# A change to a kernel

A Trainium2 kernel in Tile for eight cores. Each change is traced through the code before it is run; then its result is given, and at the end why.

## The inputs

From the reference program:

~~~python
kernel_name = 'mk_vit_tower_postln_d1_tok_img512_r4_fbab72'
~~~

The reference program's inputs, by name, type and shape, before any split over the cores:

~~~text
x: bfloat16 [64, 84, 84, 3]
L0_tok_conv_w: bfloat16 [16, 16, 15, 128]
L0_tok_conv_b: bfloat16 [128]
L0_tok_gamma: bfloat16 [128]
L0_tok_beta: bfloat16 [128]
L0_tok_dense_w: bfloat16 [128, 128]
L0_tok_dense_b: bfloat16 [128]
L0_attn_K1_w: bfloat16 [128, 128]
L0_attn_K1_b: bfloat16 [128]
L0_attn_Q1_w: bfloat16 [128, 128]
L0_attn_K2_w: bfloat16 [128, 128]
L0_attn_K2_b: bfloat16 [128]
L0_attn_Q2_w: bfloat16 [128, 128]
L0_attn_V_w: bfloat16 [128, 128]
L0_attn_lambda_q1: bfloat16 [8, 1]
L0_attn_lambda_k1: bfloat16 [8, 1]
L0_attn_lambda_q2: bfloat16 [8, 1]
L0_attn_lambda_k2: bfloat16 [8, 1]
L0_attn_gn_w: bfloat16 [128]
L0_attn_gn_b: bfloat16 [128]
L0_attn_out_w: bfloat16 [128, 128]
L0_attn_out_b: bfloat16 [128]
L0_ffn_gfc1_w: bfloat16 [128, 128]
L0_ffn_gfc1_b: bfloat16 [128]
L0_ffn_gfc2_w: bfloat16 [8, 128]
L0_ffn_gfc2_b: bfloat16 [8]
L0_ffn_W1: bfloat16 [512, 128]
L0_ffn_b1: bfloat16 [512]
L0_ffn_W2: bfloat16 [128, 512]
L0_ffn_b2: bfloat16 [128]
L0_ffn_ln_g: bfloat16 [128]
L0_ffn_ln_b: bfloat16 [128]
L0_ffn_tv_W1: bfloat16 [8, 512, 128]
L0_ffn_tv_b1: bfloat16 [8, 512]
L0_ffn_tv_W2: bfloat16 [8, 128, 512]
L0_ffn_tv_b2: bfloat16 [8, 128]
L0_ffn_tv_ln_g: bfloat16 [8, 128]
L0_ffn_tv_ln_b: bfloat16 [8, 128]
~~~

## The kernel

This version passes the check below. Parts that the changes do not touch are left out, as marked.

~~~python
import contextlib
import concourse.bass as bass
from concourse import mybir
from concourse.libnrt import PhysicalAddress
from concourse.replica_groups import logical_to_physical_core_id
from concourse.kernels.custom_comms.operand import get_peer_info
BF = mybir.dt.bfloat16
F32 = mybir.dt.float32
ACT = mybir.ActivationFunctionType
ALU = mybir.AluOpType
AX = mybir.AxisListType
def input_shard_spec():
    c8 = ("core_a", "core_b", "hbm")
    return {"x": (c8, None, None, None), "L0_ffn_tv_W1": (c8, None, None), "L0_ffn_tv_W2": (c8, None, None)}
def _t(h):
    return h[tuple(slice(None) for _ in h.shape)]
def _d(h, offset, dims):
    return bass.AP(_t(h).tensor, offset, [list(d) for d in dims])
def kernel(tc, ins, outs):
    nc = tc.nc
    I = lambda n: ins[n]
    out = outs[0]
    with tc.sbuf_pool(name="sb", bufs=1) as sb, tc.psum_pool(name="ps", bufs=1) as ps:
        ncnt = [0]
        def S(shape, dt, name):
            return sb.tile(shape, dt, name=name)
        def PB(bank, shape, dt, name):
            ncnt[0] += 1
            return ps.tile(shape, dt, name=f"{name}_{ncnt[0]}", offset=2048 * bank)
        def after(*ins):
            es = contextlib.ExitStack()
            for i in ins:
                es.enter_context(tc.issue_after(i.ins))
            return es
        nc.scalar.preload_act_table_set("natural_log_exp_and_others")
        xt = S([40, 5 + 18 * 252], BF, "xt")
        onesq = S([128, 512], BF, "onesq")
# ... lines 38 to 50 left out
        SL = {2: 0, 3: 1, 4: 2, 0: 3}
# ... lines 52 to 57 left out
        ident = S([128, 128], BF, "ident")
        nc.gpsimd.memset(ident[:], 1.0)
        nc.gpsimd.affine_select(out=ident[:], in_=ident[:], compare_op=ALU.is_equal, fill=0.0, base=0,
                                pattern=[[-1, 128]], channel_multiplier=1)
        PBASE = 56
        pm = S([128, 336], BF, "pm")
        nc.vector.memset(pm[:], 0.0)
        nc.vector.tensor_copy(
            pm[:, PBASE:PBASE + 144].rearrange("p (a b) -> p a b", a=8)[:, :, 0:16],
            ident[:].rearrange("p (a b) -> p a b", a=8),
        )
        zt = S([128, 8, 32], BF, "zt")
        qt = S([128, 2, 8, 32], BF, "qt")
        vbd = S([128, 8, 2, 4, 16], BF, "vbd")
        nc.vector.memset(zt[:], 0.0)
        nc.vector.memset(qt[:], 0.0)
        nc.vector.memset(vbd[:], 0.0)
        zer = S([128, 128], BF, "zer")
        nc.vector.memset(zer[:], 0.0)
        cbc = S([128, 1], BF, "cbc")
        nc.gpsimd.dma_start(out=cbc[:], in_=_d(I("L0_tok_conv_b"), 0, [[1, 128], [1, 1]]))
        vec = S([8, 128], BF, "vec")
        for i, n in enumerate(["L0_tok_dense_b", "L0_attn_out_b", "L0_tok_conv_b", "L0_tok_gamma", "L0_tok_beta",
                               "L0_attn_gn_w", "L0_attn_gn_b", "L0_ffn_gfc1_b"]):
            nc.gpsimd.dma_start(out=vec[i:i + 1, :], in_=_d(I(n), 0, [[128, 1], [1, 128]]))
        wn = S([128, 8, 128], BF, "wn")
        wnames = ["L0_attn_Q1_w", "L0_attn_Q2_w", "L0_attn_K1_w", "L0_attn_K2_w", "L0_attn_V_w", "L0_attn_out_w", "L0_ffn_gfc1_w"]
        dw = S([128, 128], BF, "dw")
        nc.sync.dma_start(out=dw[:], in_=_t(I("L0_tok_dense_w")))
        for i, n in enumerate(wnames):
            nc.sync.dma_start(out=wn[:, i, :], in_=_t(I(n)))
        nc.sync.dma_start(out=wn[0:8, 7, :], in_=_t(I("L0_ffn_gfc2_w")))
        w1n = S([128, 2, 4, 128], BF, "w1n")
        w2n = S([128, 2, 512], BF, "w2n")
        nc.sync.dma_start(out=w1n[:, 0, :, :], in_=_d(I("L0_ffn_tv_W1"), 0, [[512, 128], [1, 512]]))
        nc.sync.dma_start(out=w2n[:, 0, :], in_=_d(I("L0_ffn_tv_W2"), 0, [[512, 128], [1, 512]]))
        nc.sync.dma_start(out=w1n[:, 1, :, :], in_=_d(I("L0_ffn_W1"), 0, [[512, 128], [1, 512]]))
        nc.sync.dma_start(out=w2n[:, 1, :], in_=_t(I("L0_ffn_W2")))
        cen = S([128, 128], BF, "cen")
        nc.gpsimd.tensor_scalar_add(cen[:], ident[:], -1.0 / 128.0)
        lamr = S([1, 4, 8], BF, "lamr")
        for i, n in enumerate(["L0_attn_lambda_q1", "L0_attn_lambda_q2", "L0_attn_lambda_k1", "L0_attn_lambda_k2"]):
# ... lines 100 to 103 left out
        nc.gpsimd.dma_start(out=gb2c[:], in_=_d(I("L0_ffn_gfc2_b"), 0, [[1, 8], [1, 1]]))
        lmul = S([1, 2, 8], F32, "lmul")
        nc.gpsimd.tensor_mul(lmul[:], lamr[:, 0:2, :], lamr[:, 2:4, :])
        sel = S([16, 4, 128], BF, "sel")
        nc.gpsimd.memset(sel[:], 0.0)
        nc.gpsimd.tensor_scalar_mul(sel[:].rearrange("r g (a k) -> r g a k", a=4)[:, :, :, 0:25],
                                    bass.AP(ident[:].tensor, 0, [[ident[:].ap[0][0], 16], [1, 4], [4, 4], [0, 25]]), -1.0)
        tvb1 = S([128, 512], BF, "tvb1")
        tvb2 = S([9, 128], BF, "tvb2")
# ... lines 113 to 124 left out
        onef = S([1, 128], F32, "onef")
        xb = xt[:].ap[0][0]
        nc.vector.tensor_copy(xq[:], bass.AP(xt[:].tensor, 2 + 48, [[xb, 40], [252, 18], [1, 54]]))
        for j in (0, 3, 4, 2):
            d_ = xqc[:, SL[j], 0:972].rearrange("p (c r x) -> p c r x", c=3, r=18)
            s_ = bass.AP(xt[:].tensor, 2 + 48 * j, [[xb, 40], [1, 3], [252, 18], [3, 18]])
            if j == 0:
                nc.vector.tensor_copy(d_, s_)
                dv_p = nc.vector.memset(d_[:, :, :, 0:1], 0.0)
            elif j == 2:
                with after(dv_p):
                    nc.vector.tensor_copy(d_[:, 0:2], bass.AP(s_.tensor, s_.offset, [[xb, 40], [1, 2], [252, 18], [3, 18]]))
                nc.scalar.activation(d_[:, 2], bass.AP(s_.tensor, s_.offset + 2, [[xb, 40], [252, 18], [3, 18]]), ACT.Copy)
            else:
                nc.scalar.activation(d_, s_, ACT.Copy)
        nc.vector.memset(tvb1[:], 0.0)
        nc.vector.memset(tvb2c[:], 0.0)
# ... lines 142 to 149 left out
        def xtr(j, t):
            g, c = divmod(t, 3)
            r, n = R0[g] + 1, GR[g]
            m = 18 * n
            if j == 1:
                src = bass.AP(xq[:].tensor, r * 54 + c, [[xq[:].ap[0][0], 40], [3, m]])
            else:
                m = 128
                k = c * 324 + r * 18
                src = xqc[:, SL[j], k:k + 128]
            bk, tt = (0, t) if t < 5 else (1, t - 5)
            return nc.tensor.transpose(xp[0:m, bk, tt * 200 + j * 40:tt * 200 + j * 40 + 40], src, ident[0:40, 0:40])
        SH = [(0, 0), (0, -1), (0, 1), (-1, 0), (1, 0)]
        fp = [PB(4 + g, [128, 384], F32, "fp") for g in range(3)]
        we = [S([128, 384], BF, f"we{g}") for g in range(3)]
        M = [128, 128, 72]
        P0 = [0, 8, 5]
        WS = [wc[:, 0], wc[:, 1], wb[:]]
        pe_x = []
        def fold(g, i0, i1):
            k = 96 if g == 2 else 128
            for i in range(i0, i1):
                a, b = SH[i]
                off = PBASE + (R0[g] - P0[g] - a) * 18 - 1 - b
                pe_x[:] = [nc.tensor.matmul(fp[g][0:M[g], :], pm[0:k, off:off + M[g]], WS[g][:, i, :], start=(i == 0), stop=(i == 4))]
# ... lines 175 to 179 left out
        dv_xk = nc.vector.tensor_copy(xka[0:126, 0:5, :], xp[0:126, 0, 0:1000].rearrange("p (t c) -> p t c", t=5))
        nc.scalar.activation(xkb[0:126, 0:1, :], xp[0:126, 1, 0:200].rearrange("p (t c) -> p t c", t=1), ACT.Copy)
        nc.scalar.activation(xkb[0:72, 1:4, :], xp[0:72, 1, 200:800].rearrange("p (t c) -> p t c", t=3), ACT.Copy)
        with after(dv_xk):
            nc.vector.memset(mrow[:], 0.0)
# ... lines 185 to 193 left out
        for g in range(3):
            with after(*pe_x):
                fold(g, 0, 5)
            if g == 1:
                dv_w1 = nc.vector.tensor_copy(we[g][0:M[g]], fp[g][0:M[g]])
            else:
                nc.scalar.activation(we[g][0:M[g]], fp[g][0:M[g]], ACT.Copy)
        with after(dv_w1):
            nc.vector.memset(gx[:], 1.0)
            for i, (ce, cb) in enumerate([(0.030029296875, 0.76171875), (0.03 - 0.030029296875, 0.76 - 0.76171875)]):
                nc.vector.memset(coef[:, i], ce)
            nc.vector.memset(onef[:], 1.0)
        pq = []
        def P(f, *a, **k):
            with after(*pq):
                pq[:] = [f(*a, **k)]
            return pq[0]
        MM, TR = nc.tensor.matmul, nc.tensor.transpose
        cp = PB(3, [128, 512], F32, "cp")
        yp = PB(7, [128, 200], F32, "yp")
        wp = PB(2, [128, 8, 128], BF, "wp")
        wpk = PB(1, [128, 2, 128], BF, "wpk")
        wqk = S([128, 2, 8, 2, 16], BF, "wqk")
        def wqk_copy(u):
            nc.vector.tensor_copy(wqk[:, u].rearrange("p h m d -> p m h d"), (wp, wpk)[u][:, 0:2, :].rearrange("p m (h d) -> p m h d", h=8))
        for t in range(9):
            g, c = divmod(t, 3)
            K = 18 * GR[g]
            xk = xka[0:K, t, :] if t < 5 else xkb[0:K, t - 5, :]
            P(MM, yp[:], we[g][0:K, c * 128:c * 128 + 128], xk, start=(t == 0), stop=(t == 8))
            if t == 5:
                for i in range(2):
                    P(TR, wp[:, i, :], wn[:, i, :], ident[:])
                wqk_copy(0)
        yb = S([128, 8, 25], BF, "yb")
        ypv = yp[:].rearrange("p (j i b) -> p b i j", j=5, i=5)
        ybv = yb[:].rearrange("p b (i j) -> p b i j", i=5)
        dv_y = nc.vector.tensor_add(ybv, ypv, bass.AP(cbc[:].tensor, 0, [[cbc[:].ap[0][0], 128], [0, 8], [0, 5], [0, 5]]))
        P(MM, cp[:, 272:280], vec[:], ident[0:8, 0:8], start=True, stop=True)
        colb = S([128, 8], BF, "colb")
        ac_c = nc.scalar.activation(colb[:], cp[:, 272:280], ACT.Copy)
        cf = S([128, 8], F32, "cf")
        with after(dv_y):
            dv_z = nc.vector.tensor_copy(cf[:], cp[:, 272:280])
        dwp = PB(0, [128, 128], BF, "dwp")
        P(TR, dwp[:], dw[:], ident[:])
        for i in range(2):
            P(TR, wpk[:, i, :], wn[:, 2 + i, :], ident[:])
        with after(dv_z):
            wqk_copy(1)
        dwT = S([128, 128], BF, "dwT")
        with after(ac_c):
            ac_c = nc.scalar.activation(dwT[:], dwp[:], ACT.Copy)
        P(MM, cp[:, 290:291], dw[:], colb[:, 4:5], start=True, stop=True)
        yc = PB(4, [128, 200], F32, "yc")
        P(MM, yc[:], cen[:], yb[:].rearrange("p b s -> p (b s)"), start=True, stop=True)
        zb = S([128, 1], F32, "zb")
        nc.vector.tensor_add(zb[:], cp[:, 290:291], cf[:, 0:1])
        zbb = S([128, 1], BF, "zbb")
        dv_z = nc.vector.tensor_copy(zbb[:], zb[:])
        sq = S([128, 200], BF, "sq")
        with after(ac_c):
            ac_s = nc.scalar.activation(sq[:], yc[:], ACT.Square)
        wcp = PB(1, [128, 512], F32, "wcp")
        P(MM, wcp[:], dwT[:], wqk[:].rearrange("p u h m d -> p (u h m d)"), start=True, stop=True)
        wcq = S([128, 2, 2, 128], BF, "wcq")
        dv_q = []
        for u in range(2):
            with after(dv_z, *dv_q):
                dv_q.append(nc.vector.tensor_scalar_mul(wcq[:, u].rearrange("p g d -> p (g d)"), wcp[:, 256 * u:256 * u + 256], cf[:, 3:4]))
        vp = PB(5, [128, 200], F32, "vp")
        P(MM, vp[:], onesq[:, 0:128], sq[:], start=True, stop=True)
        wd = S([128, 128], BF, "wd")
        with after(ac_s):
            nc.scalar.activation(wd[:], dw[:], ACT.Copy, scale=cf[:, 3:4])
        rs1 = S([128, 200], F32, "rs1")
        nc.scalar.activation(rs1[:], vp[:], ACT.Ln, bias=1e-3, scale=1.0 / 128.0)
        w_ = wqk[:].rearrange("p u h m d -> p (u h m d)")
        for g in range(2):
            P(MM, cp[:, 284 + g:285 + g], w_[:, g * 128:g * 128 + 128], zbb[:], start=True, stop=True)
        for m in range(2):
            P(MM, cp[:, 286 + m:287 + m], mrow[:, m].rearrange("p a b c -> p (a b c)"), onesq[0:1, 0:1], start=True, stop=True)
        HS = [slice(0, 100), slice(100, 200)]
        yn = S([128, 200], BF, "yn")
        for T in (1, 0):
            ac_x = nc.scalar.activation(rs1[:, HS[T]], rs1[:, HS[T]], ACT.Exp, scale=-0.5)
            with after(*dv_q):
                dv_q.append(nc.vector.tensor_mul(yn[:, HS[T]], yc[:, HS[T]], rs1[:, HS[T]]))
        qkc = S([128, 4], F32, "qkc")
        with after(*dv_q):
            dv_k = nc.vector.tensor_copy(qkc[:], cp[:, 284:288])
        for i in (4, 5):
            P(TR, wp[:, i, :], wn[:, i, :], ident[:])
        wrest = S([128, 392], BF, "wrest")
        with after(ac_x):
            ac_w = nc.scalar.activation(wrest[:, 0:256], wp[:, 4:6, :].rearrange("p i d -> p (i d)"), ACT.Copy)
        wv, wo, wg1, wg2 = wrest[:, 0:128], wrest[:, 128:256], wrest[:, 256:384], wrest[:, 384:392]
        for i, (ce, cb) in enumerate([(0.030029296875, 0.76171875), (0.03 - 0.030029296875, 0.76 - 0.76171875)]):
            nc.gpsimd.affine_select(out=coef[:, i], in_=coef[:, i], compare_op=ALU.is_ge, fill=cb, base=7,
                                    pattern=[[0, 128]], channel_multiplier=-1)
        wown = S([128, 8, 128], BF, "wown")
        wbase = S([128, 8, 128], BF, "wbase")
        wall = S([128, 8, 8, 128], BF, "wall")
        def fw_transpose(u, w, bank):
            tw = PB(bank, [128, 4, 128], F32 if w else BF, "tw")
            for ft in range(4):
                if w == 0:
                    P(TR, tw[:, ft, :], w1n[:, u, ft, :], ident[:])
                else:
                    P(MM, tw[:, ft, :], w2n[:, u, :].rearrange("p (f t) -> p t f", t=4)[:, ft, :], cen[:], start=True, stop=True)
            return tw
        tw0 = fw_transpose(0, 0, 5)
        with after(ac_w):
            nc.scalar.activation(wown[:, 0:2], tw0[:, 0:2], ACT.Copy)
        with after(dv_k):
            nc.vector.tensor_copy(wown[:, 2:4], tw0[:, 2:4])
        qk = {1: [PB(0, [128, 2, 100], F32, "qk1"), PB(1, [128, 2, 100], F32, "qk1")], 0: [PB(2, [128, 2, 100], F32, "qk0"), None]}
        qk = {T: [a[:], b[:] if b is not None else cp[:, 0:200].rearrange("p (u s) -> p u s", u=2)] for T, (a, b) in qk.items()}
        for T in (1, 0):
            for u in range(2):
                for g in range(2):
                    P(MM, qk[T][g][:, u, :], wcq[:, u, g, :], yn[:, HS[T]], start=True, stop=True)
        zp = PB(1, [128, 200], F32, "zp")
        def q_evac(T, g):
            o_, i_ = qt[:, g, 4 * T:4 * T + 4, 0:25], qk[T][g][:, 0, :].rearrange("p (b s) -> p b s", b=4)
            if g == 0:
                return nc.vector.tensor_add(o_, i_, bass.AP(qkc[:].tensor, 0, [[qkc[:].ap[0][0], 128], [0, 4], [0, 25]]))
            return nc.scalar.activation(o_, i_, ACT.Identity, bias=qkc[:, 1:2])
        kbd = [S([128, 2, 200], BF, f"kbd{g}") for g in range(2)]
        def k_evac_v(T, g, m, n):
            k_, q_ = qk[T][g][:, 1, :], qkc[:]
            return nc.vector.tensor_mul(kbd[g][:, m:m + n, HS[T]],
                                        bass.AP(k_.tensor, k_.offset, [[k_.ap[0][0], 128], [0, n], [1, 100]]),
                                        bass.AP(q_.tensor, 2 + m, [[q_.ap[0][0], 128], [1, n], [0, 100]]))
        def k_evac_a(T, g, m):
            return nc.scalar.activation(kbd[g][:, m, HS[T]], qk[T][g][:, 1, :], ACT.Copy, scale=qkc[:, 2 + m:3 + m])
        q_evac(1, 0)
        k_evac_v(1, 0, 0, 2)
        q_evac(1, 1)
        k_evac_a(1, 1, 0)
        k_evac_a(1, 1, 1)
        k_evac_v(0, 1, 1, 1)
        q_evac(0, 0)
        dv_k = k_evac_v(0, 0, 0, 2)
        q_evac(0, 1)
        ac_q = k_evac_a(0, 1, 0)
        sp = PB(4, [128, 4, 512], F32, "sp")
        def scores(T):
            for i4 in range(4):
                b = T * 4 + i4
                for hg in range(2):
                    for a in range(4):
                        o_ = sp[32 * i4:32 * i4 + 32, a, T * 100 + hg * 50:T * 100 + hg * 50 + 50]
                        P(MM, o_, qt[32 * a:32 * a + 32, hg, b, :], kbd[hg][32 * a:32 * a + 32, :, b * 25:b * 25 + 25],
                          start=True, stop=True, tile_position=(32 * a, 32 * i4))
        st1 = PB(0, [128, 4, 4, 25], F32, "st1")
        def scores_t(hg):
            for m in range(2):
                for i4 in range(4):
                    b = 4 + i4
                    for a in range(4):
                        e = slice(32 * a, 32 * a + 32)
                        P(MM, st1[32 * a:32 * a + 25, hg * 2 + m, i4, :], kbd[hg][e, m, b * 25:b * 25 + 25],
                          qt[e, hg, b, 0:25], start=False, stop=False, tile_position=(32 * a, 32 * a))
        c2 = S([128, 1], BF, "c2")
        sv = [sp[:, :, T * 100:T * 100 + 100].rearrange("p a (g k) -> p a g k", k=25) for T in range(2)]
        mx0 = S([128, 4, 4, 1], F32, "mx0")
        mx1 = S([128, 16], BF, "mx1")
        mxT = S([16, 128], BF, "mxT")
        e0 = S([128, 4, 4, 25], F32, "e0")
        at0 = S([128, 2, 2, 4, 32], BF, "at0")
        nc.vector.memset(at0[:], 0.0)
        att = [S([128, 2, 2, 4, 32], BF, "att0"), S([128, 2, 2, 4, 25], BF, "att1")]
        scores(1)
        P(MM, zp[:], wd[:], yn[:], start=True, stop=True)
        with after(ac_q):
            ac_x = nc.scalar.activation(zt[:, :, 0:25], zp[:].rearrange("p (b s) -> p b s", b=8), ACT.Identity, bias=zb[:, 0:1])
        lexp = S([1, 2, 8], F32, "lexp")
        with after(ac_x):
            ac_x = nc.scalar.activation(lexp[:], lmul[:], ACT.Exp)
        lneg = S([1, 8, 1], F32, "lneg")
        nc.gpsimd.tensor_sub(lneg[:, :, 0], lexp[:, 1, :], lexp[:, 0, :])
        nc.gpsimd.tensor_scalar_add(lneg[:], lneg[:], -0.2)
        l16 = S([1, 8, 16], F32, "l16")
        po_l = nc.gpsimd.tensor_copy(l16[:], lneg[:].to_broadcast([1, 8, 16]))
        P(MM, st1[:].rearrange("p g i q -> p (g i q)"), zer[:], onesq[:, 0:400], start=True, stop=False)
        scores_t(0)
        with after(dv_k):
            nc.vector.tensor_reduce(out=mx1[:].rearrange("p (a g) -> p a g", a=4), in_=sv[1], op=ALU.max, axis=AX.X)
        scores(0)
        mt = cp[0:16, 320:448]
        P(MM, mt, mx1[:], ident[:], start=True, stop=True)
        scores_t(1)
        vps = PB(2, [128, 8, 2, 16], F32, "vps")
        for b in range(8):
            for a in range(4):
                P(MM, vps[32 * a:32 * a + 32, b], zt[:, b, :], wv.rearrange("p (g a d) -> p a g d", g=2, a=4)[:, a], start=True, stop=True)
        tw1 = fw_transpose(0, 1, 1)
        nc.vector.tensor_reduce(out=mx0[:, :, :, 0], in_=sv[0], op=ALU.max, axis=AX.X)
        dv_m = nc.vector.tensor_copy(mxT[:], mt)
        with after(dv_m):
            dv_e = nc.vector.tensor_sub(e0[:], sv[0], mx0[:].to_broadcast([128, 4, 4, 25]))
        for a in range(3):
            e = slice(32 * a, 32 * a + 32)
            ac_b = nc.scalar.activation(vbd[e, :, :, a, :], vps[e], ACT.Copy)
        with after(dv_e):
            dv_b = nc.vector.tensor_copy(vbd[96:128, :, :, 3, :], vps[96:128])
        with after(ac_b):
            nc.scalar.activation(at0[:, :, :, :, 0:25].rearrange("p g m a k -> p a (g m) k"), e0[:], ACT.Exp, scale=0.25)
        for g4 in range(4):
            P(MM, st1[:, g4], sel[:, g4, :], mxT[:].rearrange("p (i q) -> p i q", i=4)[:, :, 0:25], start=False, stop=(g4 == 3))
        nc.scalar.activation(att[1][:].rearrange("p g m i q -> p (g m i q)"), st1[:].rearrange("p g i q -> p (g i q)"),
                             ACT.Exp, scale=0.25)
        tp = PB(2, [128, 4, 128], BF, "tp")
        for q in range(4):
            P(TR, tp[:, q, :], at0[:].rearrange("p g m a k -> p (g m) (a k)")[:, q, :], ident[:])
        dv_t = nc.vector.tensor_copy(att[0][:].rearrange("p g m i q -> p (g m i q)"), tp[:].rearrange("p m q -> p (m q)"))
        with after(dv_b):
            nc.vector.tensor_copy(wown[:, 4:8], tw1[:])
        with tc.collective(replica_groups=[list(range(8))], shared_outs=[wall[:]], sems=1) as cc:
            (recv,) = cc.sems
            inc = cc.remote_dma_broadcast_einops(wall[:].rearrange("p e w d -> p e (w d)"), wown[:].rearrange("p w d -> p (w d)"),
                                                 remote_sem=recv, repeat="R p f -> S p R f")
            cc.wait_inc(recv, inc, acquire=[wall[:]])
        gb2f = S([8, 1], F32, "gb2f")
        nc.gpsimd.tensor_copy(gb2f[:], gb2c[:])
        tvm = S([9, 2], F32, "tvm")
        with after(dv_t):
            nc.vector.tensor_reduce(out=tvm[:, 0:1], in_=tvb2[:], op=ALU.add, axis=AX.X)
        nc.gpsimd.tensor_scalar_mul(tvm[:, 1:2], tvm[:, 0:1], 1.0 / 128.0)
        nc.gpsimd.tensor_scalar_sub(tvb2c[0:9], tvb2[:], tvm[:, 1:2])
        o = S([128, 8, 25], F32, "o")
        st = S([128, 2, 8], BF, "st")
        acs, acq = [], []
        ops = {}
        for T in (1, 0):
            atv = att[T][:]
            op = PB([5, 4][T], [128, 2, 2, 4, 32], F32, f"op{T}")
            ops[T] = op
            for hg in range(2):
                h = slice(64 * hg, 64 * hg + 64)
                if True:
                    P(MM, op[h, 1, :, :, 0:25], hones[:], atv[:, hg, :, :, 0:25], start=True, stop=True)
            for hg in range(2):
                h = slice(64 * hg, 64 * hg + 64)
                for i4 in range(4):
                    pe_o = P(MM, op[h, 0, :, i4, 0:25], vbd[:, T * 4 + i4, hg].rearrange("p a d -> p (a d)"),
                                            atv[:, hg, :, i4, 0:25], start=True, stop=True)
        P(MM, cp[:, 313:314], l16[:].rearrange("p a b -> p (a b)"), onef[:, 0:1], start=True, stop=True)
        P(MM, cp[:, 305:313], onesq[0:1, 0:128], gb2r[:], start=True, stop=True)
        pe_o = P(MM, cp[:, 316:317], wo, colb[:, 6:7], start=True, stop=True)
        with after(dv_t):
            lc = S([128, 9], F32, "lc")
            nc.vector.tensor_copy(lc[:], cp[:, 305:314])
            nc.vector.scalar_tensor_tensor(c2[:], cp[:, 316:317], cf[:, 1:2], zb[:], op0=ALU.add, op1=ALU.add)
        with after(pe_o):
            nc.tensor.matmul(cp[0:1, 320:448], c2[:], cen[:], start=True, stop=True)
            nc.tensor.matmul(cp[:, 0:128], dwT[:], cen[:], start=True, stop=True)
            nc.tensor.matmul(cp[:, 128:256], wn[:, 5, :], cen[:], start=True, stop=True)
        with after(pe_o):
            wp2 = PB(2, [128, 136], BF, "wp2")
            nc.tensor.transpose(wp2[:, 0:128], wn[:, 6, :], ident[:])
            nc.tensor.transpose(wp2[:, 128:136], wn[0:8, 7, :], ident[0:8, 0:8])
            lp = PB(6, [128, 256], F32, "lp")
            for i in range(2):
# ... lines 459 to 462 left out
        for T in (1, 0):
            i_ = slice(4 * T, 4 * T + 4)
            op = ops[T]
            rS = S([128, 2, 4, 25], F32, f"rS{T}")
            nc.scalar.activation(rS[:], op[:, 1, :, :, 0:25], ACT.Ln)
            acs.append(nc.scalar.activation(rS[:], rS[:], ACT.Exp, scale=-1.0))
            ow = S([128, 2, 4, 25], F32, f"ow{T}")
            dv_w = nc.vector.tensor_mul(ow[:], op[:, 0, :, :, 0:25], rS[:])
            dvo.append(nc.vector.scalar_tensor_tensor(o[:, i_], ow[:, 1], lc[:, 8:9], ow[:, 0], op0=ALU.mult, op1=ALU.add))
            acq.append(nc.scalar.activation(osq[:, i_], o[:, i_], ACT.Square))
        with nc.allow_low_precision("matmul operand"):
            def sums(k, T):
                i_ = slice(4 * T, 4 * T + 4)
                return nc.vector.tensor_reduce(out=st[:, k, i_], in_=[o, osq][k][:, i_], op=ALU.add, axis=AX.X)
            with after(dv_w):
                dv_s = sums(0, 1)
# ... lines 479 to 481 left out
        with after(*acs):
            nc.scalar.activation(cst[0:1, :], cp[0:1, 320:448], ACT.Copy)
            nc.scalar.activation(wrest[:, 256:392], wp2[:], ACT.Copy)
            wdC = S([128, 128], BF, "wdC")
            nc.scalar.activation(wdC[:], cp[:, 0:128], ACT.Copy, scale=cf[:, 3:4])
            wosC = S([128, 128], BF, "wosC")
        with after(acq[1]):
            nc.scalar.activation(wosC[:], cp[:, 128:256], ACT.Copy, scale=cf[:, 5:6])
            nc.scalar.activation(lng[:].rearrange("p a b -> p (a b)"), lp[:], ACT.Copy)
        gp = PB(4, [128, 16, 1], F32, "gp")
        pe_gp = nc.tensor.matmul(gp[:, :, 0], gmat[:], st[:].rearrange("p a b -> p (a b)"), start=True, stop=True)
        gv = S([128, 8], F32, "gv")
        nc.scalar.activation(gv[:], gp[:, 0:8, 0], ACT.Square, scale=1.0 / 800.0)
        nc.vector.scalar_tensor_tensor(gv[:], gp[:, 8:16, 0], 1.0 / 800.0, gv[:], op0=ALU.mult, op1=ALU.subtract)
        grs = S([128, 8, 1], F32, "grs")
        nc.scalar.activation(grs[:, :, 0], gv[:], ACT.Ln, bias=1e-5)
        ac_g = nc.scalar.activation(grs[:], grs[:], ACT.Exp, scale=-0.5)
        oc = S([128, 8, 25], F32, "oc")
        nc.vector.scalar_tensor_tensor(oc[:], gp[:, 0:8, :].to_broadcast([128, 8, 25]), -1.0 / 800.0, o[:], op0=ALU.mult, op1=ALU.add)
        on = S([128, 25, 8], BF, "on")
        nc.vector.tensor_mul(on[:].rearrange("p s b -> p b s"), oc[:], grs[:].to_broadcast([128, 8, 25]))
        with after(pe_gp):
            twb = [fw_transpose(1, w, w) for w in range(2)]
        with after(ac_g):
            nc.scalar.activation(wbase[:, 0:4], twb[0][:], ACT.Copy)
        hx = S([128, 25, 8], BF, "hx")
        hxf = hx[:].rearrange("p s b -> p (s b)")
        def warm(n):
            w = PB(2, [128, 128], F32, "w")
            for _ in range(n):
                nc.tensor.matmul(w[:], onesq[:, 0:128], onesq[:, 0:128], start=True, stop=True)
        rp = PB(6, [128, 200], F32, "rp")
        nc.tensor.matmul(rp[:], cst[:], onesq[:, 0:200], start=True, stop=False)
        nc.tensor.matmul(rp[:], wdC[:], yn[:].rearrange("p (b s) -> p s b", b=8), start=False, stop=False)
        warm(2)
        pe_rp = nc.tensor.matmul(rp[:], wosC[:], on[:].rearrange("p s b -> p (s b)"), start=False, stop=True)
        s2 = S([128, 200], BF, "s2")
        ac_s2 = nc.scalar.activation(s2[:], rp[:], ACT.Square)
        with after(ac_s2):
            nc.scalar.activation(wbase[:, 4:8], twb[1][:], ACT.Copy)
        rb = S([128, 200], BF, "rb")
        nc.vector.tensor_copy(rb[:], rp[:])
        with after(pe_rp):
            warm(4)
        v2 = PB(5, [128, 200], F32, "v2")
        pe_v2 = nc.tensor.matmul(v2[:], onesq[:, 0:128], s2[:], start=True, stop=True)
        r2 = S([128, 25, 8], F32, "r2")
        r2f = r2[:].rearrange("p s b -> p (s b)")
        def hv(ap, T):
            return ap.rearrange("p (s b) -> p s b", b=8)[:, :, 4 * T:4 * T + 4]
        for T in range(2):
            nc.scalar.activation(hv(r2f, T), hv(v2[:], T), ACT.Ln, bias=1e-5, scale=1.0 / 128.0)
        for T in range(2):
            nc.scalar.activation(hv(r2f, T), hv(r2f, T), ACT.Exp, scale=-0.5)
        with after(pe_v2):
            warm(2)
# ... lines 538 to 540 left out
        for T in range(2):
# ... lines 542 to 544 left out
        G = S([128, 8, 8], BF, "G")
        xg = S([128, 8, 25, 8], BF, "xg")
        def gscale(dst, src, e0=0, e1=8):
            n = e1 - e0
            s_ = bass.AP(src.tensor, src.offset, [[src.ap[0][0], 128], [0, n], [8, 25], [1, 8]])
            g_ = bass.AP(G[:].tensor, 8 * e0, [[G[:].ap[0][0], 128], [8, n], [0, 25], [1, 8]])
            return nc.vector.tensor_mul(dst[:, e0:e1], s_, g_)
        ghr = S([128, 25, 8], F32, "ghr")
        ghrf = ghr[:].rearrange("p s b -> p (s b)")
        ghs = S([128, 8], F32, "ghs")
        for T in range(2):
            nc.scalar.activation(hv(ghrf, T), hv(ghm[:], T), ACT.Relu, bias=cf[:, 7:8])
            nc.vector.tensor_reduce(out=ghs[:, 4 * T:4 * T + 4], in_=hv(ghrf, T).rearrange("p s b -> p b s"), op=ALU.add, axis=AX.X)
        pr = S([128, 8, 8], BF, "pr")
        wg2b = bass.AP(wrest[:].tensor, 384, [[wrest[:].ap[0][0], 128], [1, 8], [0, 8]])
        ghsb = bass.AP(ghs[:].tensor, 0, [[ghs[:].ap[0][0], 128], [0, 8], [1, 8]])
        nc.vector.tensor_mul(pr[:], wg2b, ghsb)
        ghb = S([128, 8], BF, "ghb")
        nc.gpsimd.tensor_copy(ghb[:], ghs[:])
        gq = PB(6, [128, 64], F32, "gq")
        FB = [0, 5, 4, 1]
        pe_f = [None]
        fps = []
        with after(pe_gh):
            warm(12)
        for ft in range(4):
            fps.append(PB(FB[ft], [128, 200], F32, f"f1{ft}"))
            pe_fb = nc.tensor.matmul(fps[ft][:], wbase[:, ft, :], hxf, start=True, stop=False)
        with after(pe_fb):
            pe_gq = nc.tensor.matmul(gq[:, 0:64], onesq[:, 0:128], pr[:].rearrange("p e b -> p (e b)"), start=True, stop=True)
        gq2 = PB(7, [8, 8], F32, "gq2")
        with after(pe_gq):
            nc.tensor.matmul(gq2[:], wg2, ghb[:], start=True, stop=True)
        gb = bass.AP(lc[:].tensor, 0, [[lc[:].ap[0][0], 128], [1, 8], [0, 8]])
        nc.vector.scalar_tensor_tensor(G[:], gq[:, 0:64].rearrange("p (e b) -> p e b", e=8), 1.0 / 25.0, gb, op0=ALU.mult, op1=ALU.add)
        for e0, e1 in [(0, 1), (1, 3), (3, 8)]:
            dv_x = gscale(xg[:], hx[:], e0, e1)
        gqb = bass.AP(gq2[:].tensor, gq2[:].offset, [[gq2[:].ap[0][0], 8], [0, 25], [1, 8]])
        nc.scalar.activation(gx[0:8], gqb, ACT.Identity, bias=gb2f[:, 0:1], scale=1.0 / 25.0)
        gxf = gx[:].rearrange("p s b -> p (s b)")
        H = [(0, 128), (128, 200)]
# ... lines 586 to 588 left out
        hg_ = [S([128, 8, 25, 8], BF, f"hg{ft}") for ft in range(4)]
        def f1e(ft, e0, e1):
            for e in range(e0, e1):
                pe_f[0] = nc.tensor.matmul(fps[ft][:], wall[:, e, ft, :], xg[:, e].rearrange("p s b -> p (s b)"), start=False, stop=(e == 7))
        def f1(ft, e0):
            f1e(ft, e0, 8)
            nc.scalar.activation(hr[:, ft, :], fps[ft][:], ACT.Relu)
            src = hr[:, ft, :]
            for e0 in ([0, 4] if ft == 3 else [0]):
                gscale(hg_[ft][:], src, e0, e0 + 4 if ft == 3 else 8)
# ... lines 599 to 602 left out
            def mm(tok, w, **kw):
                if u == 0:
                    return nc.tensor.matmul(fo[0][:], tok, w, **kw)
                return nc.tensor.matmul(foT[:], w, tok, **kw)
# ... lines 607 to 629 left out
        def f1b(ft):
            pe_f[0] = nc.tensor.matmul(fps[ft][:], tvb1[:].rearrange("p (f t) -> p t f", t=4)[:, ft, :], gxf, start=False, stop=False)
# ... lines 632 to 642 left out
        for ft, e0 in [(0, 3), (1, 3), (2, 0), (3, 0)]:
# ... lines 644 to 652 left out
        def rstd(varap, name):
            r = S([varap.shape[0], 1], F32, name)
            nc.scalar.activation(r[:], varap, ACT.Ln, bias=1e-5)
            nc.scalar.activation(r[:], r[:], ACT.Exp, scale=-0.5)
            return r
        SP_ = [(0, 16), (16, 9)]
        N = [128, 72]
# ... lines 660 to 665 left out
        def dv(f, *a, **k):
            with after(*last):
                last[:] = [f(*a, **k)]
        def sq3(u):
            s3 = S([N[u], 128], F32, f"s3{u}")
            nc.scalar.activation(s3[:], fo[u][:], ACT.Square, accum_out=r3[u][:])
            nc.scalar.activation(r3[u][:], r3[u][:], ACT.Ln, bias=1e-5, scale=1.0 / 128.0)
            nc.scalar.activation(r3[u][:], r3[u][:], ACT.Exp, scale=-0.5)
        def gain(u):
            dv(nc.vector.tensor_mul, t1[u][:], fo[u][:], lng[0:N[u], 0, :])
        def resid(u):
            dv(nc.vector.scalar_tensor_tensor, t2[u][:], t1[u][:], r3[u][:, 0:1], hl[u][0:N[u]], op0=ALU.mult, op1=ALU.add)
        def bn(u):
            dv(nc.vector.bn_stats, s6[u][:], t2[u][:])
        def aggr(u):
            dv(nc.vector.bn_aggr, mv[u][:], s6[u][:])
        def fin(u):
            r = rstd(mv[u][:, 1:2], f"r4{u}")
            dv(nc.vector.tensor_scalar, mine[u][:], t2[u][:], mv[u][:, 0:1], r[:, 0:1], op0=ALU.subtract, op1=ALU.mult)
# ... lines 685 to 716 left out
~~~

## The check

Each version is built for the chip and then run in the instruction-level simulator with its race detector on. The run must end, and the outputs must be finite and agree with the reference within bounds. A version can fail by a data race, a semaphore race, a deadlock, NaN or inf, wrong values, a read of memory that it has not written, or a refusal by the build. The simulator fills memory that was never written with NaN and refuses most reads of bytes that still belong to an earlier tile. Tile gives a tile its slot at its first write; tiles of one tag take their slots in the order in which the code first writes them, while other ready work may be reordered; a deadlock over slots is found when the kernel is built. The race detector takes semaphore waits and drains, with what follows from them, as order. Queue order serves between TensorE's matmuls and transposes, except in the row-tile case below; on another engine it does not order a compute instruction's write after an earlier compute instruction's read, whatever the distance. It also counts as data races, when nothing orders them, two engines on one PSUM bank and 32-partition quadrant, reads included; two matmuls from different row tiles of one tiling mode into one bank and quadrant; and two Pool instructions in which different Q7 cores both read or both write the same 16 partitions, the cores being counted from each operand's start partition. A wait on an engine's compute instruction covers its earlier compute instructions. Most reads of SBUF or PSUM bytes last written under another tensor's name are refused, padding included.

## Change 1, to the kernel above

~~~diff
--- before.py
+++ after.py
@@ -235,39 +235,45 @@
         cf = S([128, 8], F32, "cf")
         with after(dv_y):
             dv_z = nc.vector.tensor_copy(cf[:], cp[:, 272:280])
+        for i in range(2):
+            P(TR, wpk[:, i, :], wn[:, 2 + i, :], ident[:])
         dwp = PB(0, [128, 128], BF, "dwp")
         P(TR, dwp[:], dw[:], ident[:])
-        for i in range(2):
-            P(TR, wpk[:, i, :], wn[:, 2 + i, :], ident[:])
         with after(dv_z):
             wqk_copy(1)
         dwT = S([128, 128], BF, "dwT")
         with after(ac_c):
             ac_c = nc.scalar.activation(dwT[:], dwp[:], ACT.Copy)
-        P(MM, cp[:, 290:291], dw[:], colb[:, 4:5], start=True, stop=True)
         yc = PB(4, [128, 200], F32, "yc")
         P(MM, yc[:], cen[:], yb[:].rearrange("p b s -> p (b s)"), start=True, stop=True)
+        P(MM, cp[:, 290:291], dw[:], colb[:, 4:5], start=True, stop=True)
         zb = S([128, 1], F32, "zb")
         nc.vector.tensor_add(zb[:], cp[:, 290:291], cf[:, 0:1])
         zbb = S([128, 1], BF, "zbb")
-        dv_z = nc.vector.tensor_copy(zbb[:], zb[:])
+        dq = [nc.vector.tensor_copy(zbb[:], zb[:])]
+        aq = []
+        def D(f, *a, **k):
+            with after(*dq):
+                dq[:] = [f(*a, **k)]
+            return dq[0]
+        def A(*a, **k):
+            with after(*aq):
+                aq[:] = [nc.scalar.activation(*a, **k)]
+            return aq[0]
         sq = S([128, 200], BF, "sq")
         with after(ac_c):
-            ac_s = nc.scalar.activation(sq[:], yc[:], ACT.Square)
+            A(sq[:], yc[:], ACT.Square)
         wcp = PB(1, [128, 512], F32, "wcp")
         P(MM, wcp[:], dwT[:], wqk[:].rearrange("p u h m d -> p (u h m d)"), start=True, stop=True)
         wcq = S([128, 2, 2, 128], BF, "wcq")
-        dv_q = []
         for u in range(2):
-            with after(dv_z, *dv_q):
-                dv_q.append(nc.vector.tensor_scalar_mul(wcq[:, u].rearrange("p g d -> p (g d)"), wcp[:, 256 * u:256 * u + 256], cf[:, 3:4]))
+            D(nc.vector.tensor_scalar_mul, wcq[:, u].rearrange("p g d -> p (g d)"), wcp[:, 256 * u:256 * u + 256], cf[:, 3:4])
         vp = PB(5, [128, 200], F32, "vp")
         P(MM, vp[:], onesq[:, 0:128], sq[:], start=True, stop=True)
         wd = S([128, 128], BF, "wd")
-        with after(ac_s):
-            nc.scalar.activation(wd[:], dw[:], ACT.Copy, scale=cf[:, 3:4])
+        A(wd[:], dw[:], ACT.Copy, scale=cf[:, 3:4])
         rs1 = S([128, 200], F32, "rs1")
-        nc.scalar.activation(rs1[:], vp[:], ACT.Ln, bias=1e-3, scale=1.0 / 128.0)
+        A(rs1[:], vp[:], ACT.Ln, bias=1e-3, scale=1.0 / 128.0)
         w_ = wqk[:].rearrange("p u h m d -> p (u h m d)")
         for g in range(2):
             P(MM, cp[:, 284 + g:285 + g], w_[:, g * 128:g * 128 + 128], zbb[:], start=True, stop=True)
@@ -276,17 +282,14 @@
         HS = [slice(0, 100), slice(100, 200)]
         yn = S([128, 200], BF, "yn")
         for T in (1, 0):
-            ac_x = nc.scalar.activation(rs1[:, HS[T]], rs1[:, HS[T]], ACT.Exp, scale=-0.5)
-            with after(*dv_q):
-                dv_q.append(nc.vector.tensor_mul(yn[:, HS[T]], yc[:, HS[T]], rs1[:, HS[T]]))
+            A(rs1[:, HS[T]], rs1[:, HS[T]], ACT.Exp, scale=-0.5)
+            D(nc.vector.tensor_mul, yn[:, HS[T]], yc[:, HS[T]], rs1[:, HS[T]])
         qkc = S([128, 4], F32, "qkc")
-        with after(*dv_q):
-            dv_k = nc.vector.tensor_copy(qkc[:], cp[:, 284:288])
+        D(nc.vector.tensor_copy, qkc[:], cp[:, 284:288])
         for i in (4, 5):
             P(TR, wp[:, i, :], wn[:, i, :], ident[:])
         wrest = S([128, 392], BF, "wrest")
-        with after(ac_x):
-            ac_w = nc.scalar.activation(wrest[:, 0:256], wp[:, 4:6, :].rearrange("p i d -> p (i d)"), ACT.Copy)
+        A(wrest[:, 0:256], wp[:, 4:6, :].rearrange("p i d -> p (i d)"), ACT.Copy)
         wv, wo, wg1, wg2 = wrest[:, 0:128], wrest[:, 128:256], wrest[:, 256:384], wrest[:, 384:392]
         for i, (ce, cb) in enumerate([(0.030029296875, 0.76171875), (0.03 - 0.030029296875, 0.76 - 0.76171875)]):
             nc.gpsimd.affine_select(out=coef[:, i], in_=coef[:, i], compare_op=ALU.is_ge, fill=cb, base=7,
@@ -302,31 +305,37 @@
                 else:
                     P(MM, tw[:, ft, :], w2n[:, u, :].rearrange("p (f t) -> p t f", t=4)[:, ft, :], cen[:], start=True, stop=True)
             return tw
-        tw0 = fw_transpose(0, 0, 5)
-        with after(ac_w):
-            nc.scalar.activation(wown[:, 0:2], tw0[:, 0:2], ACT.Copy)
-        with after(dv_k):
-            nc.vector.tensor_copy(wown[:, 2:4], tw0[:, 2:4])
-        qk = {1: [PB(0, [128, 2, 100], F32, "qk1"), PB(1, [128, 2, 100], F32, "qk1")], 0: [PB(2, [128, 2, 100], F32, "qk0"), None]}
-        qk = {T: [a[:], b[:] if b is not None else cp[:, 0:200].rearrange("p (u s) -> p u s", u=2)] for T, (a, b) in qk.items()}
+        for h in range(2):
+            tw = PB(6 + h, [128, 2, 128], BF, "tw")
+            for i in range(2):
+                P(TR, tw[:, i, :], w1n[:, 0, 2 * h + i, :], ident[:])
+            if h:
+                D(nc.vector.tensor_copy, wown[:, 2:4], tw[:])
+            else:
+                A(wown[:, 0:2], tw[:], ACT.Copy)
+        q0 = PB(2, [128, 2, 200], F32, "q0")
+        qk = {1: [PB(g, [128, 2, 100], F32, "qk1")[:] for g in range(2)],
+              0: [q0[:, 0, :].rearrange("p (u s) -> p u s", u=2), cp[:, 0:200].rearrange("p (u s) -> p u s", u=2)]}
         for T in (1, 0):
-            for u in range(2):
-                for g in range(2):
+            for g in range(2):
+                for u in range(2):
                     P(MM, qk[T][g][:, u, :], wcq[:, u, g, :], yn[:, HS[T]], start=True, stop=True)
-        zp = PB(1, [128, 200], F32, "zp")
+        zp = q0[:, 1, :]
+        P(MM, zp, wd[:], yn[:], start=True, stop=True)
         def q_evac(T, g):
             o_, i_ = qt[:, g, 4 * T:4 * T + 4, 0:25], qk[T][g][:, 0, :].rearrange("p (b s) -> p b s", b=4)
             if g == 0:
-                return nc.vector.tensor_add(o_, i_, bass.AP(qkc[:].tensor, 0, [[qkc[:].ap[0][0], 128], [0, 4], [0, 25]]))
-            return nc.scalar.activation(o_, i_, ACT.Identity, bias=qkc[:, 1:2])
+                D(nc.vector.tensor_add, o_, i_, bass.AP(qkc[:].tensor, 0, [[qkc[:].ap[0][0], 128], [0, 4], [0, 25]]))
+            else:
+                A(o_, i_, ACT.Identity, bias=qkc[:, 1:2])
         kbd = [S([128, 2, 200], BF, f"kbd{g}") for g in range(2)]
         def k_evac_v(T, g, m, n):
             k_, q_ = qk[T][g][:, 1, :], qkc[:]
-            return nc.vector.tensor_mul(kbd[g][:, m:m + n, HS[T]],
-                                        bass.AP(k_.tensor, k_.offset, [[k_.ap[0][0], 128], [0, n], [1, 100]]),
-                                        bass.AP(q_.tensor, 2 + m, [[q_.ap[0][0], 128], [1, n], [0, 100]]))
+            D(nc.vector.tensor_mul, kbd[g][:, m:m + n, HS[T]],
+              bass.AP(k_.tensor, k_.offset, [[k_.ap[0][0], 128], [0, n], [1, 100]]),
+              bass.AP(q_.tensor, 2 + m, [[q_.ap[0][0], 128], [1, n], [0, 100]]))
         def k_evac_a(T, g, m):
-            return nc.scalar.activation(kbd[g][:, m, HS[T]], qk[T][g][:, 1, :], ACT.Copy, scale=qkc[:, 2 + m:3 + m])
+            A(kbd[g][:, m, HS[T]], qk[T][g][:, 1, :], ACT.Copy, scale=qkc[:, 2 + m:3 + m])
         q_evac(1, 0)
         k_evac_v(1, 0, 0, 2)
         q_evac(1, 1)
@@ -334,15 +343,16 @@
         k_evac_a(1, 1, 1)
         k_evac_v(0, 1, 1, 1)
         q_evac(0, 0)
-        dv_k = k_evac_v(0, 0, 0, 2)
+        k_evac_v(0, 0, 0, 2)
+        A(zt[:, :, 0:25], zp.rearrange("p (b s) -> p b s", b=8), ACT.Identity, bias=zb[:, 0:1])
         q_evac(0, 1)
-        ac_q = k_evac_a(0, 1, 0)
+        k_evac_a(0, 1, 0)
         sp = PB(4, [128, 4, 512], F32, "sp")
-        def scores(T):
+        def scores(T, a0, a1):
             for i4 in range(4):
                 b = T * 4 + i4
                 for hg in range(2):
-                    for a in range(4):
+                    for a in range(a0, a1):
                         o_ = sp[32 * i4:32 * i4 + 32, a, T * 100 + hg * 50:T * 100 + hg * 50 + 50]
                         P(MM, o_, qt[32 * a:32 * a + 32, hg, b, :], kbd[hg][32 * a:32 * a + 32, :, b * 25:b * 25 + 25],
                           start=True, stop=True, tile_position=(32 * a, 32 * i4))
@@ -359,57 +369,54 @@
         sv = [sp[:, :, T * 100:T * 100 + 100].rearrange("p a (g k) -> p a g k", k=25) for T in range(2)]
         mx0 = S([128, 4, 4, 1], F32, "mx0")
         mx1 = S([128, 16], BF, "mx1")
+        mx1v = mx1[:].rearrange("p (a g) -> p a g", a=4)
         mxT = S([16, 128], BF, "mxT")
         e0 = S([128, 4, 4, 25], F32, "e0")
         at0 = S([128, 2, 2, 4, 32], BF, "at0")
-        nc.vector.memset(at0[:], 0.0)
+        D(nc.vector.memset, at0[:], 0.0)
         att = [S([128, 2, 2, 4, 32], BF, "att0"), S([128, 2, 2, 4, 25], BF, "att1")]
-        scores(1)
-        P(MM, zp[:], wd[:], yn[:], start=True, stop=True)
-        with after(ac_q):
-            ac_x = nc.scalar.activation(zt[:, :, 0:25], zp[:].rearrange("p (b s) -> p b s", b=8), ACT.Identity, bias=zb[:, 0:1])
+        AH = [slice(0, 2), slice(2, 4)]
+        scores(1, 0, 4)
+        for h in AH:
+            D(nc.vector.tensor_reduce, out=mx1v[:, h], in_=sv[1][:, h], op=ALU.max, axis=AX.X)
         lexp = S([1, 2, 8], F32, "lexp")
-        with after(ac_x):
-            ac_x = nc.scalar.activation(lexp[:], lmul[:], ACT.Exp)
+        A(lexp[:], lmul[:], ACT.Exp)
+        vps = PB(1, [128, 8, 2, 16], F32, "vps")
+        for b in range(8):
+            for a in range(4):
+                P(MM, vps[32 * a:32 * a + 32, b], zt[:, b, :], wv.rearrange("p (g a d) -> p a g d", g=2, a=4)[:, a], start=True, stop=True)
+        for a in range(4):
+            e = slice(32 * a, 32 * a + 32)
+            A(vbd[e, :, :, a, :], vps[e], ACT.Copy)
+        scores(0, 0, 2)
+        D(nc.vector.tensor_reduce, out=mx0[:, 0:2, :, 0], in_=sv[0][:, 0:2], op=ALU.max, axis=AX.X)
+        scores(0, 2, 4)
+        D(nc.vector.tensor_reduce, out=mx0[:, 2:4, :, 0], in_=sv[0][:, 2:4], op=ALU.max, axis=AX.X)
+        mt = cp[0:16, 320:448]
+        P(MM, mt, mx1[:], ident[:], start=True, stop=True)
+        D(nc.vector.tensor_copy, mxT[:], mt)
+        P(MM, st1[:].rearrange("p g i q -> p (g i q)"), zer[:], onesq[:, 0:400], start=True, stop=False)
+        scores_t(0)
+        scores_t(1)
+        at0v = at0[:, :, :, :, 0:25].rearrange("p g m a k -> p a (g m) k")
+        for h in AH:
+            D(nc.vector.tensor_sub, e0[:, h], sv[0][:, h], mx0[:, h].to_broadcast([128, 2, 4, 25]))
+            A(at0v[:, h], e0[:, h], ACT.Exp, scale=0.25)
+        for g4 in range(4):
+            P(MM, st1[:, g4], sel[:, g4, :], mxT[:].rearrange("p (i q) -> p i q", i=4)[:, :, 0:25], start=False, stop=(g4 == 3))
+        A(att[1][:].rearrange("p g m i q -> p (g m i q)"), st1[:].rearrange("p g i q -> p (g i q)"), ACT.Exp, scale=0.25)
+        tp = PB(2, [128, 4, 128], BF, "tp")
+        tw1 = fw_transpose(0, 1, 3)
+        for q in range(4):
+            P(TR, tp[:, q, :], at0[:].rearrange("p g m a k -> p (g m) (a k)")[:, q, :], ident[:])
+        D(nc.vector.tensor_copy, wown[:, 4:6], tw1[:, 0:2])
+        dv_t = D(nc.vector.tensor_copy, att[0][:].rearrange("p g m i q -> p (g m i q)"), tp[:].rearrange("p m q -> p (m q)"))
+        A(wown[:, 6:8], tw1[:, 2:4], ACT.Copy)
         lneg = S([1, 8, 1], F32, "lneg")
         nc.gpsimd.tensor_sub(lneg[:, :, 0], lexp[:, 1, :], lexp[:, 0, :])
         nc.gpsimd.tensor_scalar_add(lneg[:], lneg[:], -0.2)
         l16 = S([1, 8, 16], F32, "l16")
         po_l = nc.gpsimd.tensor_copy(l16[:], lneg[:].to_broadcast([1, 8, 16]))
-        P(MM, st1[:].rearrange("p g i q -> p (g i q)"), zer[:], onesq[:, 0:400], start=True, stop=False)
-        scores_t(0)
-        with after(dv_k):
-            nc.vector.tensor_reduce(out=mx1[:].rearrange("p (a g) -> p a g", a=4), in_=sv[1], op=ALU.max, axis=AX.X)
-        scores(0)
-        mt = cp[0:16, 320:448]
-        P(MM, mt, mx1[:], ident[:], start=True, stop=True)
-        scores_t(1)
-        vps = PB(2, [128, 8, 2, 16], F32, "vps")
-        for b in range(8):
-            for a in range(4):
-                P(MM, vps[32 * a:32 * a + 32, b], zt[:, b, :], wv.rearrange("p (g a d) -> p a g d", g=2, a=4)[:, a], start=True, stop=True)
-        tw1 = fw_transpose(0, 1, 1)
-        nc.vector.tensor_reduce(out=mx0[:, :, :, 0], in_=sv[0], op=ALU.max, axis=AX.X)
-        dv_m = nc.vector.tensor_copy(mxT[:], mt)
-        with after(dv_m):
-            dv_e = nc.vector.tensor_sub(e0[:], sv[0], mx0[:].to_broadcast([128, 4, 4, 25]))
-        for a in range(3):
-            e = slice(32 * a, 32 * a + 32)
-            ac_b = nc.scalar.activation(vbd[e, :, :, a, :], vps[e], ACT.Copy)
-        with after(dv_e):
-            dv_b = nc.vector.tensor_copy(vbd[96:128, :, :, 3, :], vps[96:128])
-        with after(ac_b):
-            nc.scalar.activation(at0[:, :, :, :, 0:25].rearrange("p g m a k -> p a (g m) k"), e0[:], ACT.Exp, scale=0.25)
-        for g4 in range(4):
-            P(MM, st1[:, g4], sel[:, g4, :], mxT[:].rearrange("p (i q) -> p i q", i=4)[:, :, 0:25], start=False, stop=(g4 == 3))
-        nc.scalar.activation(att[1][:].rearrange("p g m i q -> p (g m i q)"), st1[:].rearrange("p g i q -> p (g i q)"),
-                             ACT.Exp, scale=0.25)
-        tp = PB(2, [128, 4, 128], BF, "tp")
-        for q in range(4):
-            P(TR, tp[:, q, :], at0[:].rearrange("p g m a k -> p (g m) (a k)")[:, q, :], ident[:])
-        dv_t = nc.vector.tensor_copy(att[0][:].rearrange("p g m i q -> p (g m i q)"), tp[:].rearrange("p m q -> p (m q)"))
-        with after(dv_b):
-            nc.vector.tensor_copy(wown[:, 4:8], tw1[:])
         with tc.collective(replica_groups=[list(range(8))], shared_outs=[wall[:]], sems=1) as cc:
             (recv,) = cc.sems
             inc = cc.remote_dma_broadcast_einops(wall[:].rearrange("p e w d -> p e (w d)"), wown[:].rearrange("p w d -> p (w d)"),
~~~

### Trace

1. Hunks in order.
 - Hunk 1: the `wpk` transposes (bank 1) move ahead of `dwp` (bank 0), and the `cp[:, 290:291]` matmul moves behind `yc` (bank 4). `D` and `A` become order chains for VectorE and ScalarE.
 - Hunk 2: the `rs1`, `yn`, `qkc` and `wrest` instructions join those chains.
 - Hunk 3: `tw0` becomes two half tiles in banks 6 and 7. `q0` in bank 2 holds both `qk[0][0]` and `zp`. The u and g loops swap.
 - Hunk 4: `zt` is evacuated before `q_evac(0, 1)`, and `scores` takes a range of `a`.
 - Hunk 5: the reductions are split by halves and `vps` moves from bank 2 to bank 1. `vbd` goes wholly to ScalarE, `tw1` moves from bank 1 to bank 3, and the `wown[:, 4:8]` copy is split in two. The `lneg` and `l16` instructions move later.

2. `wpk` before `dwp`. `wpk` sits in bank 1, where `xp[..., 1, ...]` was; its readers, the `xkb` activations, feed the `yp` matmuls, which precede it in the `P` chain. `dwp` in bank 0 follows `xp[..., 0, ...]` the same way. `wqk_copy(1)` still comes after `wpk` is written. For the moved `cp[:, 290:291]`, `zb` is the reader and stands after it. No wait points backward here.

3. The `D` and `A` helpers: does a chain close on itself? `dq` starts as `[zbb copy]`; the next calls are the two `wcq` scalings, `yn` for T=1 and T=0, then `qkc`. `aq` starts empty: `sq`, `wd`, `rs1` Ln, Exp T=1, Exp T=0, `wrest`. The first `yn` needs the Exp of T=1, which needs `vp`, which needs `sq`. PE issues `vp` after `wcp`, and `wcp` needs `dwT` and `wqk`, both made earlier. Every edge goes forward in code order.

4. Half tiles in banks 6 and 7: `PB(6 + h, [128, 2, 128], BF, "tw")` takes 512 bytes. Bank 6 held `fp[2]`, last read by the `we[2]` copy. Bank 7 held `yp`, last read by the `dv_y` add. Both readers precede. A transpose into a BF tile from BF `w1n` keeps the dtype. Row `2 * h + i` gives 0, 1, then 2, 3, which matches `wown[:, 0:2]` and `wown[:, 2:4]`. This place closes.

5. `q0`: [128, 2, 200] F32 is 1600 bytes, inside one 2 KiB bank. `q0[:, 0, :]` splits into u=0,1 of 100 columns, and `zp = q0[:, 1, :]` takes columns 200 to 399. Each matmul uses `start=True`; the Trainium skill's PSUM page says this clears written bits over the bank but not data, and no group here is left open, so no partial sum is lost. The bank held `wp`, last read by the `wrest` copy, issued before in `A`. `zp` is queued on PE after all eight score-input matmuls and before any evacuation is needed by PE, so the readers of `q0` wait on PE and not the reverse.

6. Evacuations. `D` order: `q_evac(1,0)`, `k_evac_v(1,0)`, `k_evac_v(0,1,1,1)`, `q_evac(0,0)`, `k_evac_v(0,0)`. `A` order: `q_evac(1,1)`, two `k_evac_a(1,1,m)`, `zt`, `q_evac(0,1)`, `k_evac_a(0,1,0)`. `kbd[1]` for T=0 gets m=1 from VectorE and m=0 from ScalarE, so all of it is written. `zb` bias was written long before. Same-bank readers on two engines are kept apart by the dependency tracker.

7. `sp` in banks 4 to 7: `PB(4, [128, 4, 512], F32, "sp")` is 8 KiB. Earlier tenants are `yc` (read by `yn`), `vp` (read by `rs1`), and the new half tiles in 6 and 7 (read by `wown` copies). All those reads precede the first score in their chains. Trip T=1, i4=0, hg=0, a=0 writes bank 4, columns 100 to 149; a=3 writes bank 7. A bank gets one row tile, so different row tiles do not meet in it.

8. `vps` in bank 1: the last tenant is `qk[1][1]`, read by `q_evac(1, 1)` and the two `k_evac_a(1, 1, ...)`. These are in `A` before `zt`, which `vps` needs. Then ScalarE copies `vps[e]` for a=0..3 into `vbd[e, :, :, a, :]`, all 128 partitions. `lexp` precedes them in `A` and needs only `lmul`. No cycle.

9. Split scores: `scores(0, 0, 2)` writes banks 4 and 5 after the `sv[1]` reduces, then `mx0[:, 0:2]` reads those, while `scores(0, 2, 4)` writes 6 and 7. `mt` follows on PE and `mxT` follows in `D` after both `mx0` reduces. `st1` in bank 0 follows `qk[1][0]`, whose readers are early in `D`. The `sel` matmuls need `mxT`; satisfied forward.

10. `tw1 = fw_transpose(0, 1, 3)`. Inside, `tw = PB(bank, [128, 4, 128], F32 if w else BF, "tw")` with w=1 is 4·128·4 = 2048 bytes at offset 6144: all of bank 3. Who else owns bank 3? `cp = PB(3, [128, 512], F32, "cp")`, also 2048 bytes at offset 6144. Is `cp` finished by then? `mt` is read by `mxT`, but later printed lines still use the same object:
 `P(MM, cp[:, 313:314], l16[:]...)`, `P(MM, cp[:, 305:313], ...)`, `pe_o = P(MM, cp[:, 316:317], wo, ...)`, then `cp[0:1, 320:448]`, `cp[:, 0:128]`, `cp[:, 128:256]` and the ScalarE reads into `cst`, `wdC`, `wosC`. No `cp = PB(...)` is printed in between, and the stretch from the collective to these lines is printed whole.

11. Following that through. A tile's place is released only after all of its accessors. `tw1`'s first write, the ft=0 matmul, takes the slot at that point and must wait for `cp`'s release. The release needs the matmul into `cp[:, 313:314]`. That matmul goes through `P`, whose `with after(*pq)` orders it behind the previous PE call, and the chain runs back through `op`, the `tp` transposes and the four `tw1` matmuls. So `tw1` waits for `cp`'s last use and `cp`'s last use waits for `tw1`. No reordering can break it, as `pq` fixes the PE order; before the change `tw1` used bank 1, free by then.

12. The rest of hunk 5. `tp` in bank 2 follows `q0`, which is fully read. `wown[:, 4:6]` in `D` and `wown[:, 6:8]` in `A` cover 4 to 7. `l16` moves later yet still precedes its matmul. `dv_t` is still defined for later uses. None of these adds a second fault.

13. Weighing. The bank 3 clash in steps 10 and 11 holds on every schedule and is met while slots are assigned. An alternative is an outright refusal of overlapping fixed offsets, but repeated offsets are otherwise handled by waiting. The forecast is a slot deadlock found at build: `tw1` against the live `cp`.

Verdict before the run: it deadlocks (chance of passing: 5 in 100).

### Result

The version deadlocked.

~~~text
concourse.bass_interp.DeadlockException: Deadlock detected!
Tile tw_23_606 (needed by I-607, InstMatmult from kernel.py::209) is waiting for a slot of tag 'offset=6144 bytes=2048 bufs=1 align_bytes=32' of pool 'ps' (bufs=1); all of that tag's slots are held by cp_6_303.
If the tiles on a line above must be live at the same time, raise bufs= for their tag or give some of them another tag.
If tiles on the same bytes must be live at the same time, give one of them other bytes, for example with offset= or a larger ring window.
Core 0, ins I-608, InstMatmult from kernel.py::209 deadlocked waiting for instruction I-607, InstMatmult from kernel.py::209 to start in instruction I-608
Core 0, ins I-609, InstMatmult from kernel.py::209 deadlocked waiting for instruction I-608, InstMatmult from kernel.py::209 to start in instruction I-609
Core 0, ins I-613, InstMatmult from kernel.py::209 deadlocked waiting for instruction I-611, InstMatmult from kernels/tile_own_5
~~~

## Trying a fix

Steps 10 and 11 found this: `tw_23_606`, first written by I-607, waits for the 2048-byte slot at offset 6144 that `cp_6_303` holds. `tw1` needs a bank whose tenant is finished; bank 1 has only `vps`, last read by the earlier `vbd` copies.

~~~diff
--- before.py
+++ after.py
@@ -407,5 +407,5 @@
         A(att[1][:].rearrange("p g m i q -> p (g m i q)"), st1[:].rearrange("p g i q -> p (g i q)"), ACT.Exp, scale=0.25)
         tp = PB(2, [128, 4, 128], BF, "tp")
-        tw1 = fw_transpose(0, 1, 3)
+        tw1 = fw_transpose(0, 1, 1)
         for q in range(4):
             P(TR, tp[:, q, :], at0[:].rearrange("p g m a k -> p (g m) (a k)")[:, q, :], ident[:])
~~~

In bank 1 the first `tw1` matmul waits only for the four ScalarE copies of `vps`, which stand earlier in `A` and need no later TensorE work. The tile fills 2048 bytes, exactly one bank, and the next printed tenant, `twb[1]`, comes after the `wown` copies. `tp` keeps bank 2. The remaining risk is a race or wrong value elsewhere in the reordered chains that the deadlock hid; the printed lines show none. Chance of passing: 88 in 100.

The patched version passed the check.

The run confirms that bank 1 is free in time for `tw1` and that the deadlock hid no second fault this check finds; the patched version was not run on a chip. The patch cures the fault and leaves the other hunks in place. It gives up bank 3 for `tw1`, whose first matmul now waits for the `vbd` copies of `vps`. No hunk was tested alone.

## Why change 1 failed

A tile placed on the bytes of an earlier tile waits until the last use of that earlier tile. The rule comes from Tile's slot release, which depends on all accessors of the tile. Before the change `cp` was the only tile in bank 3 from its first write on among the printed lines, and `tw1` stood in bank 1, so the late uses of `cp` held up no other tile.

On a chip. The build stops while the instructions are being ordered, so no program exists and nothing reaches a chip.

The trace in hindsight. The cause was reached. Steps 10 and 11 decided it. The message confirms the slot and its holder; the chain is read from the code.

One false step. Step 10 says "the stretch from the collective to these lines is printed whole". Lines 459 to 462 and 479 to 481 are left out before the ScalarE reads into `cst`, `wdC` and `wosC`. The matmul into `cp[:, 313:314]` comes before both gaps and is enough for the cycle.

Step 2 rests on left-out lines for the banks of `xp`. The result settles step 13's doubt whether the overlap would be refused outright: it is handled as a wait for a slot. Step 12 named no second fault, and the patched version, which passed, showed none.

To carry over. When a change moves a tile to another fixed PSUM offset, find the current tenant's remaining uses in the code, up to the last. If any of them is ordered after the new tile's first write, as by a chain like `P`, the slot wait closes a cycle.
